# A change to a kernel

A Trainium2 kernel in raw Bass. Each change is traced through the code before it is run; then its result is given, and at the end why.

## The inputs

From the reference program:

~~~python
kernel_name = 'mk_gnn_resnorm_d2_gnn_r32_08b7fe'
_drawn_inputs = setup_inputs
def setup_inputs(seed: int=0):
    np.random.seed(seed)
    _w = jnp.asarray
    def _rec_inputs():
        import jax
        import jax.numpy as jnp
        _gk = jax.random.key(seed)
        x = -0.0002117 + 1 * jax.random.normal(jax.random.fold_in(_gk, 1), (3125, 256), jnp.float32)
        src = jax.random.randint(jax.random.fold_in(_gk, 2), (50000,), 0, 3125, jnp.int32)
        dst = jnp.minimum((3125 * jax.random.uniform(jax.random.fold_in(_gk, 3), (50000,)) ** 2.0).astype(jnp.int32), 99999)
        _o = jnp.argsort(dst, stable=True)
        src = src[_o]
        dst = dst[_o]
        edge_weight = jax.random.uniform(jax.random.fold_in(_gk, 12), (50000,), jnp.float32, 0.0, 1)
        return (x, src, dst, edge_weight)
    x, src, dst, edge_weight = _rec_inputs()
    def _L0_gnn_setup():
        import jax, jax.numpy as jnp
        import numpy as np
        N_NODES = 3125
        N_EDGES = 50000
        IN_FEATS = 256
        OUT_FEATS = 256
        key = jax.random.key(seed)
        k_h, k_norm, k_w, k_b, k_src, k_dst = jax.random.split(key, 6)
        stdv = 1.0 / np.sqrt(OUT_FEATS)
        return {'h': jax.random.normal(k_h, (N_NODES, IN_FEATS), dtype=jnp.float32), 'sym_norm': jax.random.uniform(k_norm, (N_EDGES,), dtype=jnp.float32), 'W': jax.random.uniform(k_w, (IN_FEATS, OUT_FEATS), dtype=jnp.float32, minval=-stdv, maxval=stdv), 'b': jax.random.uniform(k_b, (OUT_FEATS,), dtype=jnp.float32, minval=-stdv, maxval=stdv), 'src': jax.random.randint(k_src, (N_EDGES,), 0, N_NODES, dtype=jnp.int32), 'dst': jax.random.randint(k_dst, (N_EDGES,), 0, N_NODES, dtype=jnp.int32)}
    _L0_gnn_all = _L0_gnn_setup()
    _L0_gnn_in = {k: v for k, v in _L0_gnn_all.items() if k in ('W', 'b')}
    del _L0_gnn_all
    def _L1_gnn_setup():
        import jax, jax.numpy as jnp
        import numpy as np
        N_NODES = 50000
        N_EDGES = 25000
        HIDDEN = 256
        K_HOP = 3
        key = jax.random.key(seed)
        k1, k2, k3, k4 = jax.random.split(key, 4)
        x = jax.random.normal(k1, (N_NODES, HIDDEN), dtype=jnp.float32)
        W = jax.random.normal(k2, (K_HOP, HIDDEN, HIDDEN), dtype=jnp.float32) / jnp.sqrt(HIDDEN).astype(jnp.float32)
        b = jnp.zeros((K_HOP, HIDDEN), dtype=jnp.float32)
        src = jax.random.randint(k3, (N_EDGES,), 0, N_NODES, dtype=jnp.int32)
        dst = jax.random.randint(k4, (N_EDGES,), 0, N_NODES, dtype=jnp.int32)
        return {'x': x, 'W': W, 'b': b, 'src': src, 'dst': dst}
    _L1_gnn_all = _L1_gnn_setup()
    _L1_gnn_in = {k: v for k, v in _L1_gnn_all.items() if k in ('W', 'b')}
    del _L1_gnn_all
    return {'x': x, 'src': src, 'dst': dst, 'edge_weight': edge_weight, 'L0_gnn_W': _L0_gnn_in['W'], 'L0_gnn_b': _L0_gnn_in['b'], 'L1_gnn_W': _L1_gnn_in['W'], 'L1_gnn_b': _L1_gnn_in['b']}
def setup_inputs(seed=0):
    import zlib
    import numpy as np
    out = dict(_drawn_inputs(seed))
    spreads = {'L1_gnn_b': (0.0, 0.1)}
    factors = {'L0_gnn_b': 2.893}
    for name, (base, spread) in spreads.items():
        noise = np.random.default_rng([zlib.crc32(name.encode()), seed]).standard_normal(out[name].shape)
        drawn = base * np.exp(spread * noise) if base else spread * noise
        out[name] = jnp.asarray(drawn.astype(out[name].dtype))
    for name, factor in factors.items():
        out[name] = (out[name] * factor).astype(out[name].dtype)
    return out
~~~

## The kernel

This version passes the check below. Parts that the changes do not touch are left out, as marked.

~~~python
import concourse.bass as bass
from concourse import mybir
from contextlib import ExitStack
F32 = mybir.dt.float32
F16 = mybir.dt.float16
BF16 = mybir.dt.bfloat16
I32 = mybir.dt.int32
ALU = mybir.AluOpType
ACT = mybir.ActivationFunctionType
AX = mybir.AxisListType
P = 128
N, D, E = 3125, 256, 50000
HOPS = 3
NT = -(-N // P)
NLAST = N - (NT - 1) * P
NPAD = NT * P
HALVES = D // P
PARTS = 3
BC = 2
UB = 4
UC = UB * BC
NU = -(-E // (P * UC))
CH = NU * UC
SETS = 2
NPAIRS = NU // 2
assert NU == 2 * NPAIRS + 1
NB = NU * UB
W = 64
WB = 32
WA = 16
ND = 1536
GC = 512
GD = ND // GC
AW = ND + WA
ACCW = NPAD + W
MN = NT * WA
LEAD = 9
DENSE_UNITS = 9
GROUPS = ((0, 5), (5, 10), (10, 14), (14, 18), (18, 22), (22, NT))
EVACS = (4, 7, DENSE_UNITS)
CHOOSE = 3
NG = len(GROUPS)
MIN_UNITS = DENSE_UNITS + NG
PADU = NG + 1
HEAD = 21
TURN = 384
PAD_DST = 8000
EXACT = 256.0
SPREAD = 16
EPS = 1e-5
def gnn_program(nc, x, src_c, dst_c, wt_c, dst_r, w0, b0, w1, b1, out):
    ctx = ExitStack()
    with ctx:
        def sb(name, shape, dt):
            return ctx.enter_context(nc.sbuf_tensor(name, shape, dt))
        def ps(name, shape):
            return ctx.enter_context(nc.psum_tensor(name, shape, F32))
        def sem(name):
            return ctx.enter_context(nc.semaphore(name))
        stat_d = nc.dram_tensor("stat_d", (2, CH), F32).ap()
        x1_d = nc.dram_tensor("x1_d", (NPAD, D), F32).ap()
        hp_d = [nc.dram_tensor(f"hp_d{i}", (NPAD, PARTS * D), BF16).ap() for i in range(2)]
        src = sb("src", [P, CH + PADU * UC], I32)
# ... lines 64 to 72 left out
        KEY, SRCR, LOC, WT, SRCT = range(5)
# ... lines 74 to 81 left out
        scf = sb("scf", [P, 6 + NG], F32)
        scal = sb("scal", [P, 5 + NG], I32)
# ... lines 84 to 89 left out
        zcol = sb("zcol", [P, 1], F32)
# ... lines 91 to 97 left out
        A = sb("A", [P, NT, AW], BF16)
        hp = sb("hp", [P, NT, PARTS, D], BF16)
        acc = sb("acc", [P, HALVES, ACCW], F32)
        rows = sb("rows", [P, UC, PARTS * D], BF16)
        rows_f = rows[:, :, :].bitcast(F32)
        stage = sb("stage", [P, SETS * UC], I32)
        hot_1 = sb("hot_1", [P, UC, W], BF16)
        hp_flat = hp[:, :, :, :].rearrange("p q k d -> p (q k d)")
        at = [0]
        def in_hp(shape, dt):
            size = 1
            for n in shape[1:]:
                size *= n
            size *= 2 if dt in (F32, I32) else 1
            view = hp_flat[0:shape[0], at[0]:at[0] + size]
            at[0] += size
            return view if dt is BF16 else view.bitcast(dt)
        hot_m = in_hp([P, UC, MN], BF16).rearrange("p (k m) -> p k m", k=UC)
        hot_r = [in_hp([P, UC, P], BF16).rearrange("p (k m) -> p k m", k=UC) for _ in range(SETS)]
        hot_q = [in_hp([P, UC, NT], BF16).rearrange("p (k m) -> p k m", k=UC) for _ in range(SETS)]
        hot_w = [in_hp([P, UC, W], F32).rearrange("p (k m) -> p k m", k=UC) for _ in range(SETS)]
        share_a = in_hp([P, UC, MN], BF16).rearrange("p (k m) -> p k m", k=UC)
        srcq = in_hp([P, CH], F32)
        cbase = in_hp([P, CH], F32)
        cloc = in_hp([P, CH], F32)
        atab = in_hp([P, UC + CH], I32)
        bt1 = in_hp([P, NB], F32)
        second_rows = at[0]
        itmp = in_hp([P, CH], I32)
        wt = in_hp([P, CH], F32)
        RD = BC * BC * P
        drow_i = in_hp([NB // BC, RD], I32)
        drow = in_hp([NB // BC, RD], F32)
        at[0] = second_rows
        rows_2 = in_hp([P, UC, D], F32).rearrange("p (k d) -> p k d", k=UC)
        def row_slot(p, k):
            return rows_2[:, k, :] if p else rows_f[:, k, 0:D]
        norm = sb("norm", [P, 2, NT], F32)
        ring = sb("ring", [P, ACCW], F32)
        indeg = ring[0:1, :]
# ... lines 138 to 145 left out
        def xp_of(f):
            return xp_mid if 0 < f < HOPS else xp
        def vv_of(f):
            return vv_mid if 0 < f < HOPS else vv
# ... lines 150 to 158 left out
        def share_bank(f, i):
            return psG if i == 0 else psH
        def share(f, b):
            at = (b % 2) * HALVES * W
            bank = share_bank(f, b // 2) if f or b < 2 else psW[b - 2]
            return bank[:, at:at + HALVES * W].rearrange("p (h d) -> p h d", h=HALVES)
        def share_deg(f, b):
            at = 2 * HALVES * W + (b % 2) * W
            return share_bank(f, b // 2)[0:1, at:at + W]
        s_in = sem("s_in")
        s_inr = sem("s_inr")
        s_wts = sem("s_wts")
        s_iota = sem("s_iota")
        s_const = sem("s_const")
        s_hist = sem("s_hist")
        s_srow = sem("s_srow")
        s_sd = sem("s_sd")
        s_st = sem("s_st")
        s_scal = sem("s_scal")
        s_dve = sem("s_dve")
        s_tick = sem("s_tick")
# ... lines 180 to 187 left out
        s_evac = sem("s_evac")
        s_adda = sem("s_adda")
# ... lines 190 to 194 left out
        def phase_sems(f):
            first, last, name = f == 0, f == HOPS, f"f{f}"
            def only(use, what):
                return sem(f"{name}_{what}") if use else None
            return {
                "landed": [[sem(f"{name}_landed{p}_{b}") for b in range(UB)] for p in range(SETS)] if first
                else [sem(f"{name}_landed{b}") for b in range(UB)],
                "staged": sem(f"{name}_staged"),
                "hot": sem(f"{name}_hot"),
                "done": sem(f"{name}_done"),
                "added": sem(f"{name}_added"),
# ... lines 206 to 223 left out
        S = [phase_sems(f) for f in range(HOPS + 1)]
        EARLY = {
            "landed": [sem(f"early_landed{b}") for b in range(UB)],
            "staged": sem("early_staged"),
            "hot": sem("early_hot"),
            "done": sem("early_done"),
            "added": sem("early_added"),
            "degs": sem("early_degs"),
        }
        def tile_rows(t):
            return NLAST if t == NT - 1 else P
        def even_parts(t):
            even = tile_rows(t) // SPREAD * SPREAD
            return [r for r in ((0, even), (even, tile_rows(t))) if r[0] < r[1]]
        def rounds_of(eng):
            return eng.value_load(scal[0:1, 0:1], min_val=1, max_val=NPAD // WA + 1)
        def build_pairs_of(eng):
            return eng.value_load(scal[0:1, 1:2], min_val=1, max_val=NPAIRS)
        def first_unit_of(eng):
            return eng.value_load(scal[0:1, 2:3], min_val=0, max_val=NU - MIN_UNITS)
        def hop_units_of(eng):
            return eng.value_load(scal[0:1, 3:4], min_val=MIN_UNITS, max_val=NU)
        def group_units_of(eng):
            return [eng.value_load(scal[0:1, 5 + g:6 + g], min_val=DENSE_UNITS + 1 + g, max_val=NU + g)
                    for g in range(NG)]
        def extra_rounds_of(eng):
            return eng.value_load(scal[0:1, 4:5], min_val=0, max_val=NPAD // WA)
        def unit_at(first, i):
            return nc.s_assert_within(first + i, 0, NU + PADU - 1,
                                      skip_runtime_bounds_check_because="first + units = NU, and the tables are padded")
        def first_block_loops(eng, unit, ahead=None, after_build=None, after=None):
            eng.wait_ge(s_scal, 1)
            rounds = rounds_of(eng)
            nbp = build_pairs_of(eng)
            nbu = 2 * nbp + 1
            def pair(m, j, build):
                for p in (1, 0):
                    u = 2 * m + 2 - p
                    use = j * NPAIRS + m if p else j * (NPAIRS + 1) + m + 1
                    unit(u, p, use, j * NU + u, j * nbu + u if build else None)
            with eng.Fori(0, rounds) as j:
                if ahead:
                    ahead(j)
                unit(0, 0, j * (NPAIRS + 1), j * NU, j * nbu)
                with eng.Fori(0, nbp) as m:
                    pair(m, j, True)
                if after_build:
                    after_build(j * nbu + nbu, nbu)
                with eng.If(nbp < NPAIRS):
                    with eng.Fori(nbp, NPAIRS) as m:
                        pair(m, j, False)
                if after:
                    after(j * NU + NU)
        def free_at(first, q, b):
            return q * UB + UB + b + 1 if first else q * UB + b + 1
        def build_bank(b):
            return psA[b % 2][:, :].rearrange("p (c m) -> p c m", c=BC)[:, :, 0:MN]
        def col_sum(g):
            return (psA[1][0:1, 0:GC], psA[1][0:1, GC:2 * GC], psG[0:1, 0:GC])[g]
        def psD(g, h):
            return psA[g][:, h * GC:(h + 1) * GC] if g < 2 else psW[h][:, :]
        OPEN0, CLOSE0 = 11, 4
        PER0 = OPEN0 + CLOSE0
        CLEARS = 3
        ADDA = 1 + (UB - 1) * BC
        block = ctx.enter_context(nc.Block())
        @block.sync
        def _(sp):
            sp.dma_start(drow_i[:, :], dst_r).then_inc(s_inr, 16)
            sp.dma_start(src[:, 0:CH], src_c).then_inc(s_in, 16)
            sp.dma_start(dst_i[:, :], dst_c).then_inc(s_in, 16)
            sp.dma_start(wt[:, :], wt_c).then_inc(s_in, 16)
            sp.wait_ge(s_srow, 1)
            sp.dma_start(stat_d.rearrange("k (p j) -> p k j", j=BC * BC), srow[:, :, :]).then_inc(s_sd, 16)
            sp.wait_ge(s_sd, 16)
            sp.dma_start(stat[:, :, :], stat_d.unsqueeze(0).to_broadcast([P, 2, CH])).then_inc(s_st, 16)
            sp.dma_start(W0[:, :, :], w0.rearrange("(h p) n -> p h n", p=P)).then_inc(s_wts, 16)
            sp.dma_start(W1[:, :, :, :], w1.rearrange("k (h p) n -> p k h n", p=P)).then_inc(s_wts, 16)
            sp.dma_start(b0s[:, :], b0.unsqueeze(0)).then_inc(s_wts, 16)
            sp.dma_start(b1s[:, :, :], b1.unsqueeze(0).to_broadcast([P, HOPS, D])).then_inc(s_wts, 16)
            for f in range(HOPS + 1):
                s = S[f]
                last = f == HOPS
                source = x if f == 0 else x1_d
                slots = res if last else xin
                depth = slots.shape[1]
                def load(t):
                    k, n = t % depth, P if last else tile_rows(t)
                    if t >= depth:
                        sp.wait_ge(s["free"], t - depth + 1)
                    if t == NT - 1 and f == 0:
                        sp.wait_ge(s_const, 2)
                    sp.dma_start(slots[0:n, k, :], source[t * P:t * P + n, :]).then_inc(s["xin"][k], 16)
                if f == 0 or last:
                    for t in range(depth - 1):
                        load(t)
                for step in range(NT + 3):
                    t = step
                    if (f == 0 or last) and t < NT:
                        if t + depth - 1 < NT:
                            load(t + depth - 1)
                        if f == 0:
                            sp.wait_ge(s_xr, t + 1)
                            sp.dma_start(x1_d[t * P:(t + 1) * P, :], xr[:, t % 4, :]).then_inc(s["out"][t % 4], 16)
                        else:
                            sp.wait_ge(s["nrm"], t + 1)
                            for lo, hi in even_parts(t):
                                sp.dma_start(out[t * P + lo:t * P + hi, :],
                                             xp[lo:hi, t % 4, :]).then_inc(s["out"][t % 4], 16)
                    t = step - 3
                    if not last and t >= 0:
                        sp.wait_ge(s["low"], t + 1)
                        sp.dma_start(hp_d[f % 2][t * P:(t + 1) * P, :],
                                     hp[:, t, :, :].rearrange("p k d -> p (k d)")).then_inc(s["hpd"], 16)
                if f == 0 or last:
                    for k in range(4):
                        stored = sum(len(even_parts(t)) if last else 1 for t in range(k, NT, 4))
                        sp.wait_ge(s["out"][k], 16 * stored)
                if not last:
                    sp.wait_ge(s["hpd"], 16 * NT)
        @block.gpsimd
        def _(pool):
            pool.iota(iotm[:, :], [[1, MN]], base=0, channel_multiplier=0,
                      allow_small_or_imprecise_dtypes=True).then_inc(s_iota, 1)
            pool.iota(iotr[:, :], [[1, P]], base=0, channel_multiplier=0,
                      allow_small_or_imprecise_dtypes=True).then_inc(s_iota, 1)
            pool.iota(iotw[:, :], [[1, W]], base=0, channel_multiplier=0,
                      allow_small_or_imprecise_dtypes=True).then_inc(s_iota, 1)
            pool.iota(uidx[:, :], [[1, NU], [0, UB]], base=0, channel_multiplier=0,
                      allow_small_or_imprecise_dtypes=True).then_inc(s_iota, 1)
            pool.iota(upto[:, UB:], [[2, NPAIRS], [0, 2 * UB]], base=3, channel_multiplier=0,
                      allow_small_or_imprecise_dtypes=True).then_inc(s_iota, 1)
            pool.memset(acc[:, :, :], 0.0).then_inc(S[0]["added"], 1)
            pool.wait_ge(s_wts, 64)
            rest = vv[0:1, 0, :]
            nc.gpsimd.tensor_copy(b0p[:, 0, :], b0s[:, :]).then_inc(s_b0, 1)
            pool.wait_ge(s_b0, 1)
            nc.gpsimd.tensor_tensor(rest, b0s[:, :], b0p[:, 0, :], ALU.subtract).then_inc(s_b0, 1)
            pool.wait_ge(s_b0, 2)
            nc.gpsimd.tensor_copy(b0p[:, 1, :], rest).then_inc(s_b0, 1)
            pool.wait_ge(s_b0, 3)
            nc.gpsimd.tensor_tensor(b0p[:, 2, :], rest, b0p[:, 1, :], ALU.subtract).then_inc(s_b0, 1)
            def first_unit(u, p, use, q, qb):
                for b in range(UB):
                    pool.wait_ge(S[0]["staged"], q * UB + b + 1)
                    pool.sem_inc(s_tick, 1)
                    for c in range(BC):
                        k = b * BC + c
                        at = p * UC + k
                        pool.indirect_dma_start(row_slot(p, k), None, x,
                                                bass.IndirectOffsetOnAxis(ap=stage[:, at:at + 1], axis=0)
                                                ).then_inc(S[0]["landed"][p][b], 16)
            first_block_loops(pool, first_unit)
            for t in range(NT):
                pool.wait_ge(S[0]["nrm"], t + 1)
                if t >= 4:
                    pool.wait_ge(S[0]["out"][t % 4], 16 * (t // 4))
                if t >= 2:
                    pool.wait_ge(S[0]["low"], t - 1)
                nc.gpsimd.tensor_tensor(xr[:, t % 4, :], xp[:, t % 4, :], b1s[:, HOPS - 1, :],
                                        ALU.add).then_inc(s_xr, 1)
                done = t * P
                pool.memset(acc[:, :, done:ACCW if t == NT - 1 else done + P], 0.0).then_inc(S[1]["clear"], 1)
            pool.wait_ge(s_scal, 2)
            units = hop_units_of(pool)
            extra = extra_rounds_of(pool)
            early = pool.snap(extra * units)
            group_units = None
            for f in range(1, HOPS + 1):
                s, prev = S[f], S[f - 1]
                if f > 1:
                    pool.wait_ge(prev["lin"], HEAD)
                    pool.memset(acc[:, :, 0:HEAD * P], 0.0).then_inc(s["clear"], 1)
                    pool.wait_ge(prev["lin"], NT)
                    pool.memset(acc[:, :, HEAD * P:], 0.0).then_inc(s["clear"], 1)
                def hop_unit(r, q, e, opens=False):
                    for b in range(UB):
                        pool.wait_ge(r["staged"], e * UB + b + 1)
                        pool.wait_ge(r["done"], q * UB + b + 1)
                        if opens and b == 0:
                            pool.wait_ge(prev["hpd"], 16 * NT)
                        pool.sem_inc(s_tick, 1)
                        for c in range(BC):
                            k = b * BC + c
                            pool.indirect_dma_start(rows[:, k, :], None, hp_d[(f - 1) % 2],
                                                    bass.IndirectOffsetOnAxis(ap=stage[:, k:k + 1], axis=0)
                                                    ).then_inc(r["landed"][b], 16)
                with pool.If(extra > 0):
                    pool.wait_ge(prev["hpd"], 16 * NT)
# ... lines 413 to 419 left out
                if f == 1:
                    pool.wait_ge(s_scal, 3)
                    group_units = group_units_of(pool)
                with pool.Fori(DENSE_UNITS, group_units[NG - 1]) as i:
                    hop_unit(s, i, i)
        @block.scalar
        def _(act):
            act.wait_ge(s_const, 1)
            nc.scalar.copy(A[:, :, :].rearrange("p q d -> p (q d)").bitcast(F32),
                           zcol[:, 0:1].to_broadcast([P, NT * AW // 2])).then_inc(s_adda, 1)
            act.sem_inc(s_adda, ADDA - 1)
            act.sem_inc(s_evac, 2)
            act.wait_ge(s_in, 48)
            def evacuate(b, n):
                act.wait_ge(s_bld, n + 1 + UB)
                act.wait_ge(s_adda, n * BC + 1)
                slot = b * BC
                nc.scalar.copy(share_a[:, slot:slot + BC, :], build_bank(b)).then_inc(s_evac, 1)
            def first_unit(u, p, use, q, qb):
                first = isinstance(u, int)
                for b in range(UB):
                    act.wait_ge(S[0]["done"], free_at(first, q, b))
                    at = p * UC + b * BC
                    nc.scalar.copy(stage[:, at:at + BC],
                                   src[:, bass.ds(u * UC + b * BC, BC)]).then_inc(S[0]["staged"], 1)
                    if qb is not None and b == UB - 1:
                        evacuate(0, qb * UB)
                    elif qb is not None and not first:
                        evacuate(b + 1, (qb - 1) * UB + b + 1)
            def close_build(qb, nbu):
                for b in range(1, UB):
                    evacuate(b, (qb - 1) * UB + b)
            def clear():
                for bank in (psG, *psW):
                    nc.scalar.copy(bank[:, :], zcol[:, 0:1].to_broadcast([P, GC])).then_inc(s_clear, 1)
            def open_round(j):
                with act.If(j > 0):
                    act.wait_ge(S[0]["round"], j * PER0 + CLOSE0 + 1)
                    act.sem_inc(s_tick, 1)
                    clear()
                act.wait_ge(s_clear, j * CLEARS + CLEARS)
                act.sem_inc(s_tick, 1)
            act.wait_ge(s_const, 1)
            clear()
            first_block_loops(act, first_unit, ahead=open_round, after_build=close_build)
            act.wait_ge(s_deg, 1)
            nc.scalar.activation(norm[:, 0, :], norm[:, 0, :], ACT.Sqrt).then_inc(s_norm, 1)
            act.wait_ge(s_norm, 1)
            def tail(f, steps):
                s = S[f]
                last = f == HOPS
                xp, vv = xp_of(f), vv_of(f)
                for t in steps:
# ... lines 473 to 487 left out
                    if not last and 0 <= m < NT:
                        act.wait_ge(s["rem"], m + 1)
                        nc.scalar.copy(hp[:, m, 1, :], vv[:, m % 4, :]).then_inc(s["mid"], 1)
            tail(0, range(NT + 2))
            act.wait_ge(s_scal, 2)
            first, units = first_unit_of(act), hop_units_of(act)
            extra = extra_rounds_of(act)
            early = act.snap(extra * units)
            for f in range(1, HOPS + 1):
                s = S[f]
                def stage_block(r, i, b):
                    nc.scalar.copy(stage[:, b * BC:(b + 1) * BC],
                                   src[:, bass.ds(unit_at(first, i) * UC + b * BC, BC)]).then_inc(r["staged"], 1)
                def stage_first(r):
                    for b in range(UB):
                        stage_block(r, 0, b)
                def stage_ahead(r, i, q):
                    for b in range(UB):
                        act.wait_ge(r["landed"][b], (q * 16 + 16) * BC)
                        act.sem_inc(s_tick, 1)
                        stage_block(r, i + 1, b)
                with act.If(extra > 0):
                    with act.Fori(0, extra) as j:
                        stage_first(EARLY)
                        with act.Fori(0, units) as i:
                            stage_ahead(EARLY, i, early * (f - 1) + j * units + i)
                        act.wait_ge(EARLY["staged"], ((early + extra) * (f - 1) + (j + 1) * (units + 1)) * UB)
                        act.sem_inc(s_tick, 1)
                stage_first(s)
                with act.Fori(0, DENSE_UNITS) as i:
                    stage_ahead(s, i, i)
                if f == 1:
                    act.wait_ge(s_scal, 3)
                    group_units = group_units_of(act)
                at = DENSE_UNITS
# ... lines 523 to 531 left out
        def _(dve):
            chain = [0]
            def start(ins):
                chain[0] += 1
                ins.then_inc(s_dve, 1)
                return chain[0]
            def link(ins):
                dve.wait_ge(s_dve, start(ins))
            ops = {"ts": nc.vector.tensor_scalar, "tt": nc.vector.tensor_tensor,
                   "stt": nc.vector.scalar_tensor_tensor, "cp": nc.vector.tensor_copy,
                   "red": nc.vector.tensor_reduce, "set": nc.vector.memset,
                   "rec": nc.vector.reciprocal}
            def v(name, *args, **kw):
                link(ops[name](*args, **kw))
            def by_unit(tab):
                return tab[:, :].rearrange("p (u c) -> p u c", c=UC)
            def column(i):
                return edge_tab[:, :, i, :]
            def per_chunk(tab):
                return tab[:, :].unsqueeze(2).to_broadcast([P, NB, BC])
            def per_block(tab):
                return tab[:, :].rearrange("p (b c) -> p b c", c=BC)
            nc.vector.memset(zcol[:, :], 0.0).then_inc(s_const, 1)
            v("set", zeros[:, :], 0.0)
            v("set", ones[:, :], 1.0)
# ... lines 557 to 563 left out
            v("set", atab[:, 0:UC], 0)
            nc.vector.memset(xin[:, :, :], 0.0).then_inc(s_const, 1)
            dve.wait_ge(s_inr, 16)
            v("cp", drow[:, :], drow_i[:, :])
            rows_v = drow[:, :].rearrange("p (j e) -> p j e", j=BC * BC)
            v("red", srow[:, 0, :], rows_v, axis=AX.X, op=ALU.min)
            even = itmp[0:NB // BC, 0:BC * BC]
            v("cp", even, srow[:, 0, :])
            v("ts", even, even, -2, None, ALU.bitwise_and)
            v("cp", srow[:, 0, :], even)
            v("stt", drow[:, :], drow[:, :], float(NPAD), drow[:, :], ALU.is_lt, ALU.mult)
            nc.vector.tensor_reduce(srow[:, 1, :], rows_v, axis=AX.X, op=ALU.max).then_inc(s_srow, 1)
            dve.wait_ge(s_in, 48)
            v("cp", dst[:, :], dst_i[:, :])
            v("ts", itmp[:, :], src[:, 0:CH], P - 1, None, ALU.bitwise_and)
            v("cp", column(SRCR), by_unit(itmp))
            v("cp", column(WT), by_unit(wt))
            v("ts", itmp[:, :], src[:, 0:CH], 7, None, ALU.arith_shift_right)
            v("cp", srcq[:, :], itmp[:, :])
            v("ts", tmp[:, :], dst[:, :], float(NPAD), 64.0, ALU.is_ge, ALU.mult)
            v("tt", column(SRCT), by_unit(srcq), by_unit(tmp), ALU.add)
            dve.wait_ge(s_st, 16)
            dve.wait_ge(s_iota, 5)
            v("red", gbase[:, :], per_block(stat[:, 0, :]), axis=AX.X, op=ALU.min)
            v("cp", cbase[:, :], stat[:, 0, :])
            v("stt", bt1[:, :], gbase[:, :], float(ND), upto[:, :], ALU.is_lt, ALU.mult)
            v("red", scf[:, 1:2], bt1[:, :], axis=AX.X, op=ALU.max)
            v("ts", scf[:, 1:2], scf[:, 1:2], 3.0, None, ALU.max)
            v("ts", wstep[:, :], uidx[:, :], scf[:, 1:2], float(WB - W), ALU.is_lt, ALU.mult)
            v("ts", wstep[:, :], wstep[:, :], float(W), None, ALU.add)
            v("tt", tmp[:, :], stat[:, 1, :], stat[:, 0, :], ALU.subtract)
            v("red", bt0[:, :], per_block(tmp), axis=AX.X, op=ALU.max)
            v("ts", bt0[:, :], bt0[:, :], 1.0 / WA, None, ALU.mult)
            v("stt", bt0[:, :], wstep[:, :], float(WB), bt0[:, :], ALU.is_equal, ALU.mult)
# ... lines 598 to 608 left out
            v("ts", scf[:, 1:2], scf[:, 1:2], -1.0, 0.5, ALU.add, ALU.mult)
            nc.vector.tensor_copy(scal[:, 0:2], scf[:, 0:2]).then_inc(s_scal, 1)
            def open_block(j):
                with dve.If(j > 0):
                    run_chain(S[0]["round"], j * PER0, close_first)
                run_chain(S[0]["round"], j * PER0 + CLOSE0, open_first)
                dve.wait_ge(s_clear, j * CLEARS + CLEARS)
                dve.sem_inc(s_tick, 1)
            def run_chain(chained, done, steps):
                for i, make in enumerate(steps):
                    make().then_inc(chained, 1)
                    dve.wait_ge(chained, done + i + 1)
                dve.sem_inc(s_tick, 1)
            vec = nc.vector
# ... lines 623 to 643 left out
            def starts(tab, at, n, most):
                _, regs = nc.values_load_multi_w_load_instructions(
                    tab[0:1, bass.ds(at, n)], engines=[mybir.EngineType.DVE], min_val=0, max_val=most,
                    skip_runtime_bounds_check_because="the starts are clamped to it")
                return regs
            def add_gather(b, gst, q, width):
                dve.wait_ge(S[0]["done"], q * UB + SETS * UB + (1 if b < 2 else b) + 1)
                dve.wait_ge(S[0]["added"], q * UB + b + 1)
                win = acc[:, :, bass.ds(gst[b], width)]
                vec.tensor_tensor(win, win, share(0, b)[:, :, 0:width], ALU.add).then_inc(S[0]["added"], 1)
            def add_build(b, c, ast, n):
                if c == 0:
                    dve.wait_ge(s_evac, n + 3)
                dve.wait_ge(s_adda, n * BC + c + ADDA)
                win = A[:, :, bass.ds(ast[b * BC + c], WA)]
                vec.tensor_tensor(win, win, share_a[:, b * BC + c, :].rearrange("p (q d) -> p q d", d=WA),
                                  ALU.add).then_inc(s_adda, 1)
            def first_unit(u, p, use, q, qb):
                s = S[0]
                first = isinstance(u, int)
                width = W if qb is None else WB
                unit_tab = unit_tabs[p]
                vec.tensor_copy(unit_tab[:, :, :].rearrange("p i c -> p (i c)"),
                                edge_mem[:, bass.ds(u * 5 * UC, 5 * UC)]
                                ).then_inc(s_unit, 1)
                adds, builds = not first, not first and qb is not None
                gst = starts(gtab, u * UB, UB, NPAD) if adds else None
                ast = starts(atab, u * UC, UC, ND) if builds else None
                dve.wait_ge(s_unit, q + 1)
                def gather_add(b):
                    if adds:
                        add_gather(b, gst, q - 1, width)
                def build_add(b, c):
                    if builds:
                        add_build(b, c, ast, (qb - 1) * UB + b)
                for b in range(UB):
                    c0 = b * BC
                    dve.wait_ge(s["done"], free_at(first, q, b))
                    if qb is not None:
                        dve.wait_ge(s_bld, qb * UB + b + 1)
                    hot = hot_w[p][:, c0:c0 + BC, 0:width]
                    def spread(i, n):
                        return unit_tab[:, i, c0:c0 + BC].unsqueeze(2).to_broadcast([P, BC, n])
                    vec.tensor_tensor(hot, iotw[:, 0:width].unsqueeze(1).to_broadcast([P, BC, width]),
                                      spread(LOC, width), ALU.is_equal).then_inc(s_eq, 1)
                    if b >= 2:
                        build_add(b - 1, 0)
                    vec.tensor_tensor(hot_q[p][:, c0:c0 + BC, :], iotr[:, 0:NT].unsqueeze(1).to_broadcast([P, BC, NT]),
                                      spread(SRCT, NT), ALU.is_equal)
                    for c in range(BC):
                        k = c0 + c
                        last = vec.tensor_scalar(hot_r[p][:, k, :], iotr[:, :], unit_tab[:, SRCR, k:k + 1], None,
                                                 ALU.is_equal)
                        if qb is not None:
                            last = vec.tensor_scalar(hot_m[:, k, :], iotm[:, :], unit_tab[:, KEY, k:k + 1], None,
                                                     ALU.is_equal)
                        if c == 0:
                            dve.wait_ge(s_eq, q * UB + b + 1)
                            vec.tensor_tensor(hot, hot, spread(WT, width), ALU.mult)
                            if b >= 2:
                                build_add(b - 1, 1)
                    last.then_inc(s["hot"], 1)
                    if b == 1:
                        for i in range(2):
                            gather_add(i)
                            build_add(0, i)
                    elif b == 2:
                        gather_add(2)
                    elif b == 3:
                        build_add(3, 0)
                        gather_add(3)
                        build_add(3, 1)
            def close_build(qb, nbu):
                ast = starts(atab, nbu * UC, UC, ND)
                for b in range(UB):
                    for c in range(BC):
                        add_build(b, c, ast, (qb - 1) * UB + b)
            def first_close(q):
                gst = starts(gtab, NU * UB, UB, NPAD)
                for b in range(UB):
                    add_gather(b, gst, q - 1, W)
# ... lines 725 to 737 left out
            def choose_path():
                dve.wait_ge(s_vsum, 1)
                v("ts", thr[:, 1:2], psH[:, P:P + 1], 0.0, None, ALU.is_equal)
                v("ts", thr[:, 0:1], thr[:, 1:2], float(ND), None, ALU.mult)
                v("tt", scf[:, 2:3], scf[:, 2:3], thr[:, 1:2], ALU.mult)
                v("ts", scf[:, 3:4], scf[:, 2:3], -1.0, float(NU), ALU.mult, ALU.add)
                v("ts", scf[:, 4:5], scf[:, 0:1], -1.0, None, ALU.add)
                vec.tensor_copy(scal[:, 2:5], scf[:, 2:5]).then_inc(s_scal, 1)
# ... lines 746 to 814 left out
            PERH = len(select) + len(next_gather)
# ... lines 816 to 846 left out
                def hots(r, i, pair):
                    at = unit_at(first, i) * UC + pair * BC
                    n = 2 * BC
                    vec.tensor_tensor(hot_1[:, pair * BC:pair * BC + n, :],
                                      iotr[:, 0:W].unsqueeze(1).to_broadcast([P, n, W]),
                                      dsel_all[:, bass.ds(at, n)].unsqueeze(2).to_broadcast([P, n, W]),
                                      ALU.is_equal).then_inc(r["hot"], 1)
                def hop_unit(r, i, q):
                    gst = starts(gtab, unit_at(first, i) * UB + UB, UB, NPAD)
                    for pair in (0, 2):
                        dve.wait_ge(r["done"], q * UB + UB + pair + 2)
                        for b in (pair, pair + 1):
                            dve.wait_ge(r["added"], q * UB + UB + b)
                            win = acc[:, :, bass.ds(gst[b], W)]
                            vec.tensor_tensor(win, win, share(f, b), ALU.add).then_inc(r["added"], 1)
                            if f == 1:
                                dve.wait_ge(r["degs"], q * UB + UB + b)
                                win = indeg[:, bass.ds(gst[b], W)]
                                vec.tensor_tensor(win, win, share_deg(f, b), ALU.add).then_inc(r["degs"], 1)
                        hots(r, i + 1, pair)
                def hots_first(r):
                    for pair in (0, 2):
                        hots(r, 0, pair)
                def open_adds(r):
                    dve.sem_inc(r["added"], UB)
                    if f == 1:
                        dve.sem_inc(r["degs"], UB)
                def dense_out(g, to):
                    dve.wait_ge(s["added"], to * UB + UB)
                    dve.wait_ge(s["dense"], g + 1)
                    for h in range(HALVES):
                        win = acc[:, h, g * GC:(g + 1) * GC]
                        vec.scalar_tensor_tensor(win, psD(g, h), thr[:, 1:2], win, ALU.mult,
                                                 ALU.add).then_inc(s["aggr"], 1)
                    dve.wait_ge(s["aggr"], (g + 1) * HALVES)
# ... lines 882 to 924 left out
            pe.sem_inc(S[0]["done"], SETS * UB)
            def first_round(j):
                pe.wait_ge(s_clear, j * CLEARS + CLEARS)
                pe.wait_ge(S[0]["added"], j * NU * UB + 1)
            def first_unit(u, p, use, q, qb):
                s = S[0]
                first = isinstance(u, int)
                for b in range(UB):
                    slots = range(b * BC, (b + 1) * BC)
                    pe.wait_ge(s["hot"], q * UB + b + 1)
                    for k in slots:
                        mm(hist, hot_r[p][:, k, :], hot_q[p][:, k, :], start=False, stop=False)
                    if qb is not None:
                        pe.wait_ge(s_evac, qb * UB + b + 1)
                        for k in slots:
                            last = mm(psA[b % 2][:, (k - slots[0]) * GC:(k - slots[0]) * GC + MN], hot_r[p][:, k, :],
                                      hot_m[:, k, :], start=True, stop=True)
                        last.then_inc(s_bld, 1)
                    pe.wait_ge(s["landed"][p][b], (use * 16 + 16) * BC)
                    if not first and b != 1:
                        pe.wait_ge(s["added"], q * UB - 2 + max(b, 1))
                    width = W if qb is None else WB
                    for h in range(HALVES):
                        for k in slots:
                            last = mm(share(0, b)[:, h, 0:width], row_slot(p, k)[:, h * P:(h + 1) * P],
                                      hot_w[p][:, k, 0:width], start=k == slots[0], stop=k == slots[-1])
                    last.then_inc(s["done"], 1)
# ... lines 952 to 958 left out
            def lin(f, t, last_step):
                s = S[f]
                if t >= 2:
                    pe.wait_ge(s["free"] if f in (0, HOPS) else s["nrm"], t - 1)
                for h in range(HALVES):
                    lhs = acc[:, h, t * P:(t + 1) * P]
                    rhs = W1[:, f - 1, h, :] if f else W0[:, h, :]
                    last = mm(psW[t % 2][:, 0:D], lhs, rhs, start=h == 0, stop=last_step and h == HALVES - 1)
                return last
# ... lines 968 to 1012 left out
                def gather_unit(r, q, e):
                    landed = pe.snap((q * 16 + 16) * BC)
                    for b in range(UB):
                        gather_block(r, q, e, b, landed)
# ... lines 1017 to 1032 left out
                        pe.sem_inc(EARLY["done"], UB)
# ... lines 1034 to 1039 left out
                pe.sem_inc(s["done"], UB)
# ... lines 1041 to 1069 left out
def kernel(x, src, dst, edge_weight, L0_gnn_W, L0_gnn_b, L1_gnn_W, L1_gnn_b):
# ... lines 1071 to 1073 left out
    def padded(a, fill):
        return np.concatenate([np.asarray(a), np.full(CH * P - E, fill, np.asarray(a).dtype)])
    def columns(a):
        return np.ascontiguousarray(a.reshape(CH, P).T)
# ... lines 1078 to 1090 left out
    ins = [nc.dram_tensor(k + "_in", a.shape, mybir.dt.from_np(a.dtype), kind="ExternalInput").ap()
           for k, a in arrays.items()]
    out = nc.dram_tensor("out_0", (N, D), F32, kind="ExternalOutput").ap()
# ... lines 1094 to 1097 left out
~~~

## The check

Each version is built for the chip and then run in the instruction-level simulator with its race detector on. The run must end, and the outputs must be finite and agree with the reference within bounds. A version can fail by a data race, a semaphore race, a deadlock, NaN or inf, wrong values, a read of memory that it has not written, or a refusal by the build. The simulator fills memory that was never written with NaN and refuses most reads of bytes that still belong to an earlier tile.

## Change 1, to the kernel above

~~~diff
--- before.py
+++ after.py
@@ -112,8 +112,15 @@
             view = hp_flat[0:shape[0], at[0]:at[0] + size]
             at[0] += size
             return view if dt is BF16 else view.bitcast(dt)
+        RD = BC * BC * P
+        itmp = in_hp([P, CH], I32)
+        wt = in_hp([P, CH], F32)
+        drow_i = in_hp([NB // BC, RD], I32)
+        drow = in_hp([NB // BC, RD], F32)
+        prelude, at[0] = at[0], 0
         hot_m = in_hp([P, UC, MN], BF16).rearrange("p (k m) -> p k m", k=UC)
         hot_r = [in_hp([P, UC, P], BF16).rearrange("p (k m) -> p k m", k=UC) for _ in range(SETS)]
+        assert prelude <= at[0]
         hot_q = [in_hp([P, UC, NT], BF16).rearrange("p (k m) -> p k m", k=UC) for _ in range(SETS)]
         hot_w = [in_hp([P, UC, W], F32).rearrange("p (k m) -> p k m", k=UC) for _ in range(SETS)]
         share_a = in_hp([P, UC, MN], BF16).rearrange("p (k m) -> p k m", k=UC)
@@ -122,13 +129,6 @@
         cloc = in_hp([P, CH], F32)
         atab = in_hp([P, UC + CH], I32)
         bt1 = in_hp([P, NB], F32)
-        second_rows = at[0]
-        itmp = in_hp([P, CH], I32)
-        wt = in_hp([P, CH], F32)
-        RD = BC * BC * P
-        drow_i = in_hp([NB // BC, RD], I32)
-        drow = in_hp([NB // BC, RD], F32)
-        at[0] = second_rows
         rows_2 = in_hp([P, UC, D], F32).rearrange("p (k d) -> p k d", k=UC)
         def row_slot(p, k):
             return rows_2[:, k, :] if p else rows_f[:, k, 0:D]
@@ -167,6 +167,7 @@
             return share_bank(f, b // 2)[0:1, at:at + W]
         s_in = sem("s_in")
         s_inr = sem("s_inr")
+        s_src = sem("s_src")
         s_wts = sem("s_wts")
         s_iota = sem("s_iota")
         s_const = sem("s_const")
@@ -238,7 +239,7 @@
         def rounds_of(eng):
             return eng.value_load(scal[0:1, 0:1], min_val=1, max_val=NPAD // WA + 1)
         def build_pairs_of(eng):
-            return eng.value_load(scal[0:1, 1:2], min_val=1, max_val=NPAIRS)
+            return eng.value_load(scal[0:1, 1:2], min_val=2, max_val=NPAIRS)
         def first_unit_of(eng):
             return eng.value_load(scal[0:1, 2:3], min_val=0, max_val=NU - MIN_UNITS)
         def hop_units_of(eng):
@@ -251,7 +252,7 @@
         def unit_at(first, i):
             return nc.s_assert_within(first + i, 0, NU + PADU - 1,
                                       skip_runtime_bounds_check_because="first + units = NU, and the tables are padded")
-        def first_block_loops(eng, unit, ahead=None, after_build=None, after=None):
+        def first_block_loops(eng, unit, ahead=None, after_build=None, after=None, peel=False):
             eng.wait_ge(s_scal, 1)
             rounds = rounds_of(eng)
             nbp = build_pairs_of(eng)
@@ -265,7 +266,9 @@
                 if ahead:
                     ahead(j)
                 unit(0, 0, j * (NPAIRS + 1), j * NU, j * nbu)
-                with eng.Fori(0, nbp) as m:
+                if peel:
+                    pair(0, j, True)
+                with eng.Fori(1 if peel else 0, nbp) as m:
                     pair(m, j, True)
                 if after_build:
                     after_build(j * nbu + nbu, nbu)
@@ -290,7 +293,7 @@
         @block.sync
         def _(sp):
             sp.dma_start(drow_i[:, :], dst_r).then_inc(s_inr, 16)
-            sp.dma_start(src[:, 0:CH], src_c).then_inc(s_in, 16)
+            sp.dma_start(src[:, 0:CH], src_c).then_inc(s_src, 16)
             sp.dma_start(dst_i[:, :], dst_c).then_inc(s_in, 16)
             sp.dma_start(wt[:, :], wt_c).then_inc(s_in, 16)
             sp.wait_ge(s_srow, 1)
@@ -353,7 +356,18 @@
                       allow_small_or_imprecise_dtypes=True).then_inc(s_iota, 1)
             pool.iota(upto[:, UB:], [[2, NPAIRS], [0, 2 * UB]], base=3, channel_multiplier=0,
                       allow_small_or_imprecise_dtypes=True).then_inc(s_iota, 1)
-            pool.memset(acc[:, :, :], 0.0).then_inc(S[0]["added"], 1)
+            def gather_unit(p, q):
+                for b in range(UB):
+                    pool.wait_ge(S[0]["staged"], q * UB + b + 1)
+                    pool.sem_inc(s_tick, 1)
+                    for c in range(BC):
+                        k = b * BC + c
+                        at = p * UC + k
+                        pool.indirect_dma_start(row_slot(p, k), None, x,
+                                                bass.IndirectOffsetOnAxis(ap=stage[:, at:at + 1], axis=0)
+                                                ).then_inc(S[0]["landed"][p][b], 16)
+            for p in range(SETS):
+                gather_unit(p, p)
             pool.wait_ge(s_wts, 64)
             rest = vv[0:1, 0, :]
             nc.gpsimd.tensor_copy(b0p[:, 0, :], b0s[:, :]).then_inc(s_b0, 1)
@@ -363,17 +377,15 @@
             nc.gpsimd.tensor_copy(b0p[:, 1, :], rest).then_inc(s_b0, 1)
             pool.wait_ge(s_b0, 3)
             nc.gpsimd.tensor_tensor(b0p[:, 2, :], rest, b0p[:, 1, :], ALU.subtract).then_inc(s_b0, 1)
-            def first_unit(u, p, use, q, qb):
-                for b in range(UB):
-                    pool.wait_ge(S[0]["staged"], q * UB + b + 1)
-                    pool.sem_inc(s_tick, 1)
-                    for c in range(BC):
-                        k = b * BC + c
-                        at = p * UC + k
-                        pool.indirect_dma_start(row_slot(p, k), None, x,
-                                                bass.IndirectOffsetOnAxis(ap=stage[:, at:at + 1], axis=0)
-                                                ).then_inc(S[0]["landed"][p][b], 16)
-            first_block_loops(pool, first_unit)
+            pool.wait_ge(s_scal, 1)
+            with pool.Fori(0, rounds_of(pool)) as j:
+                with pool.If(j > 0):
+                    for p in range(SETS):
+                        gather_unit(p, j * NU + p)
+                gather_unit(0, j * NU + 2)
+                with pool.Fori(1, NPAIRS) as m:
+                    gather_unit(1, j * NU + 2 * m + 1)
+                    gather_unit(0, j * NU + 2 * m + 2)
             for t in range(NT):
                 pool.wait_ge(S[0]["nrm"], t + 1)
                 if t >= 4:
@@ -424,27 +436,28 @@
                     hop_unit(s, i, i)
         @block.scalar
         def _(act):
+            act.wait_ge(s_src, 16)
+            nc.scalar.copy(stage[:, :], src[:, 0:SETS * UC]).then_inc(S[0]["staged"], SETS * UB)
             act.wait_ge(s_const, 1)
-            nc.scalar.copy(A[:, :, :].rearrange("p q d -> p (q d)").bitcast(F32),
-                           zcol[:, 0:1].to_broadcast([P, NT * AW // 2])).then_inc(s_adda, 1)
-            act.sem_inc(s_adda, ADDA - 1)
-            act.sem_inc(s_evac, 2)
-            act.wait_ge(s_in, 48)
+            nc.scalar.copy(acc[:, :, :].rearrange("p h n -> p (h n)"),
+                           zcol[:, 0:1].to_broadcast([P, HALVES * ACCW])).then_inc(S[0]["added"], 1)
             def evacuate(b, n):
                 act.wait_ge(s_bld, n + 1 + UB)
                 act.wait_ge(s_adda, n * BC + 1)
                 slot = b * BC
                 nc.scalar.copy(share_a[:, slot:slot + BC, :], build_bank(b)).then_inc(s_evac, 1)
+            def stage_block(u, p, q, b):
+                act.wait_ge(S[0]["done"], free_at(isinstance(u, int) and u == 0, q, b))
+                at = p * UC + b * BC
+                nc.scalar.copy(stage[:, at:at + BC],
+                               src[:, bass.ds(u * UC + b * BC, BC)]).then_inc(S[0]["staged"], 1)
             def first_unit(u, p, use, q, qb):
-                first = isinstance(u, int)
                 for b in range(UB):
-                    act.wait_ge(S[0]["done"], free_at(first, q, b))
-                    at = p * UC + b * BC
-                    nc.scalar.copy(stage[:, at:at + BC],
-                                   src[:, bass.ds(u * UC + b * BC, BC)]).then_inc(S[0]["staged"], 1)
+                    if not isinstance(u, int) or u >= SETS:
+                        stage_block(u, p, q, b)
                     if qb is not None and b == UB - 1:
                         evacuate(0, qb * UB)
-                    elif qb is not None and not first:
+                    elif qb is not None and not (isinstance(u, int) and u == 0):
                         evacuate(b + 1, (qb - 1) * UB + b + 1)
             def close_build(qb, nbu):
                 for b in range(1, UB):
@@ -457,11 +470,17 @@
                     act.wait_ge(S[0]["round"], j * PER0 + CLOSE0 + 1)
                     act.sem_inc(s_tick, 1)
                     clear()
+                    for p in range(SETS):
+                        for b in range(UB):
+                            stage_block(p, p, j * NU + p, b)
                 act.wait_ge(s_clear, j * CLEARS + CLEARS)
                 act.sem_inc(s_tick, 1)
-            act.wait_ge(s_const, 1)
             clear()
-            first_block_loops(act, first_unit, ahead=open_round, after_build=close_build)
+            nc.scalar.copy(A[:, :, :].rearrange("p q d -> p (q d)").bitcast(F32),
+                           zcol[:, 0:1].to_broadcast([P, NT * AW // 2])).then_inc(s_adda, 1)
+            act.sem_inc(s_adda, ADDA - 1)
+            act.sem_inc(s_evac, 2)
+            first_block_loops(act, first_unit, ahead=open_round, after_build=close_build, peel=True)
             act.wait_ge(s_deg, 1)
             nc.scalar.activation(norm[:, 0, :], norm[:, 0, :], ACT.Sqrt).then_inc(s_norm, 1)
             act.wait_ge(s_norm, 1)
@@ -573,7 +592,8 @@
             v("cp", srow[:, 0, :], even)
             v("stt", drow[:, :], drow[:, :], float(NPAD), drow[:, :], ALU.is_lt, ALU.mult)
             nc.vector.tensor_reduce(srow[:, 1, :], rows_v, axis=AX.X, op=ALU.max).then_inc(s_srow, 1)
-            dve.wait_ge(s_in, 48)
+            dve.wait_ge(s_src, 16)
+            dve.wait_ge(s_in, 32)
             v("cp", dst[:, :], dst_i[:, :])
             v("ts", itmp[:, :], src[:, 0:CH], P - 1, None, ALU.bitwise_and)
             v("cp", column(SRCR), by_unit(itmp))
@@ -588,7 +608,7 @@
             v("cp", cbase[:, :], stat[:, 0, :])
             v("stt", bt1[:, :], gbase[:, :], float(ND), upto[:, :], ALU.is_lt, ALU.mult)
             v("red", scf[:, 1:2], bt1[:, :], axis=AX.X, op=ALU.max)
-            v("ts", scf[:, 1:2], scf[:, 1:2], 3.0, None, ALU.max)
+            v("ts", scf[:, 1:2], scf[:, 1:2], 5.0, None, ALU.max)
             v("ts", wstep[:, :], uidx[:, :], scf[:, 1:2], float(WB - W), ALU.is_lt, ALU.mult)
             v("ts", wstep[:, :], wstep[:, :], float(W), None, ALU.add)
             v("tt", tmp[:, :], stat[:, 1, :], stat[:, 0, :], ALU.subtract)
~~~

### Trace

1. The diff, in order.
 - `itmp`, `wt`, `drow_i`, `drow` move from over `rows_2` to over `hot_m`/`hot_r`, with an assert.
 - A new semaphore `s_src` takes the `src` load, leaving two loads on `s_in`.
 - The minimum of `build_pairs_of` becomes 2; `first_block_loops` gains `peel`.
 - Pool: the `acc` memset goes, two gather units run before the `b0` split, and the unit loop is written out.
 - Scalar: one copy fills all of `stage` (`staged` +8). It zeroes `acc` (`added` +1), then runs `clear()`, then zeroes `A`. Staging of units 0 and 1 of later rounds moves to `open_round`.
 - Vector: waits `s_src` 16 and `s_in` 32; the clamp 3.0 becomes 5.0.

2. Layout. CH = 392, NB = 196, RD = 512. In BF16 elements: `itmp` 784, `wt` 784, `drow_i` 1024, `drow` 1024, so prelude = 3616. `hot_m` is 8*400 = 3200 and two `hot_r` are 2048, so `at[0]` is 5248 and the assert holds. Later offsets do not move, because the old code also reset to `second_rows` before `rows_2`. `rows_2` ends where it did. No buffer grows.

3. Can `hot_m` or `hot_r` overwrite live prelude data? Their writers are Vector instructions in `first_unit`, which come after the whole prelude on the same engine. The prelude's readers go through `v`, whose `link` waits on each completion. The `srow[:, 1, :]` reduce is unchained, but later chained instructions follow it on the strict FIFO queue, and `s_srow` feeds the `s_st` chain that Vector waits for. The loads into `wt` and `drow_i` are closed by `s_in` 32 and `s_inr` 16. PE reads these buffers only after `hot`. No overlap in time is left.

4. Are the `s_in` counts right? `dst_i` and `wt` give 16 each, so 32 requires both full counts. `src` is alone on `s_src`, and 16 means it has landed. Scalar dropped `s_in` 48 but reads only `src`, under `s_src`. Vector waits for both semaphores before reading `src` and `dst_i`. Closed.

5. Early gathers. `stage` has SETS*UC = 16 columns, and `src[:, 0:16]` holds units 0 and 1. Columns 0–7 serve p = 0 and 8–15 serve p = 1, matching `at = p * UC + k`. `staged` becomes 8. Pool's `gather_unit(0, 0)` waits 1..4 and `gather_unit(1, 1)` waits 5..8, all met by that copy's completion. Destinations are `rows_f` and `rows_2`. The first is a tensor of its own; the second no longer lies over `itmp`, `wt` or `drow`, and no printed prelude write reaches it. This is why the missing `s_scal` wait is harmless here.

6. Is `.then_inc(S[0]["staged"], SETS * UB)` legal on a compute instruction? The Trainium skill's overview says that compute semaphores increment by 1 and DMA semaphores by 16. The kernel's other printed compute increments are 1, with bulk amounts through `sem_inc`, as in `act.sem_inc(s_adda, ADDA - 1)`. That sentence can be a usage convention or a builder rule, and no printed line shows a check. Semantically the value 8 is exactly what the waits need. It stays as a residual risk of refusal.

7. Counts for unit 2. Act: `stage_block(2, 0, 2, b)` is not first and waits `done` ≥ 2*4+b+1 = 9+b. PE starts `done` at 8, and unit 0 block b raises it to 9+b, so the slot is free. Its increments bring `staged` to 9..12, and Pool's `gather_unit(0, 2)` waits 9..12. `landed[0][b]` is then at use 1, and PE waits (1*16+16)*2 = 64, which is two gathers of two DMAs. A middle trip, m = 10: Pool issues q 21 on p = 1 and 22 on p = 0, as `pair` does. Last, m = 23: q 47 and 48. That is 24 + 25 = 49 units. Matches.

8. Peeling on Scalar. `unit(0, …)` skips staging and evacuates only `evacuate(0, qb*UB)`, as before. `pair(0, j, True)` with u = 1 skips staging but evacuates b+1 of the previous unit for b = 0..2, as the register form did. u = 2 stages. `Fori(1, nbp)` then has nbp-1 ≥ 1 trips. Vector and PE still use `Fori(0, nbp)`: the same number of units and the same `nbu`.

9. The clamp. `scf` ≥ 5 gives (5-1)*0.5 = 2, agreeing with `min_val=2`; the largest, 49, gives 24. `wstep` is computed after the clamp, so widths and round counts see the same value. About 70% of edges fall below 1536, so the true value is near 35 and the clamp does not bind.

10. Later rounds, j ≥ 1. `open_round` waits on `round`, clears, then stages p = 0 with q = 49j: `free_at(True)` = 196j+4+b+1, which is unit 48 of the previous round finishing block b. For p = 1, q = 49j+1: 196j+4+b+1 again, stricter than unit 47. Could that wait hang? It needs only previous-round PE work, while the `round` wait already follows the previous round's close. Pool's `If(j > 0)` then waits `staged` at 196j+1..196j+8, and Scalar supplies exactly 8 before unit 2. No cycle.

11. `acc` zeroing by Scalar. `zcol` is ready by `s_const` 1. The flattened view is 2*3264 = 6528 FP32 per partition, an SBUF write legal for Scalar. Vector's first `add_gather` (q argument 0) waits `added` ≥ 1 and PE's `first_round` also waits 1, so the count that Pool used to give now comes from Scalar. Pool's later memsets of `acc` follow `nrm`, after all first-block work.

12. `A` zeroing now follows `clear()`. `add_build` waits n*BC+c+7, and the total before any add is 1+6 = 7, so the copy itself must finish. `s_evac` still starts at 2. `clear()` uses `zcol` after the same `s_const` wait. Delay only.

13. Could Pool stall before serving someone? Its early gathers need only `s_src` and Scalar's first copy, and the iotas that Vector waits on are issued before them. `s_wts` needs `s_srow`, which Vector produces without Pool's gathers. No cycle.

14. `phase_sems`, `gather_block` and `tail` are partly left out; the verdict does not lean on them. The riskiest new access is the early gather into `rows_2`, closed by moving the prelude over `hot_m`/`hot_r` and by `staged`. The only open doubt is the increment of 8. The forecast is that the version passes.

Verdict before the run: it passes the check (chance of passing: 77 in 100).

### Result

The version passed the check. It also gave the right result on a Trainium2 chip.

## Why change 1 passed

A near version failed with a data race:

~~~text
RaceCondition: Single-core race (core 0)
WRITE(hp) without proper synchronization with prior op READ(hp) which is DVE instruction #17, but this WRITE is only synchronized with DVE instructions through #0. The current op is SDMA packets on SWDGE queue 0 (qPoolDynamic) engines 0,1,2,3,4,5,6,7,8,9,10,11,12,13,14,15 (#8 on engine 0).
Prior Instruction I-4217 : DVE TensorCopy wait:S[s_dve]>=14 out=[dt.float32@srow_set:[[8, 98], [1, 4]]] in=[dt.int32@hp_set+7220:[[9600, 98], [1, 4]]]  update:S[s_dve]++1
[cut]
~~~

From that version to this one:

~~~diff
--- before.py
+++ after.py
@@ -113,6 +113,13 @@
             at[0] += size
             return view if dt is BF16 else view.bitcast(dt)
+        RD = BC * BC * P
+        itmp = in_hp([P, CH], I32)
+        wt = in_hp([P, CH], F32)
+        drow_i = in_hp([NB // BC, RD], I32)
+        drow = in_hp([NB // BC, RD], F32)
+        prelude, at[0] = at[0], 0
         hot_m = in_hp([P, UC, MN], BF16).rearrange("p (k m) -> p k m", k=UC)
         hot_r = [in_hp([P, UC, P], BF16).rearrange("p (k m) -> p k m", k=UC) for _ in range(SETS)]
+        assert prelude <= at[0]
         hot_q = [in_hp([P, UC, NT], BF16).rearrange("p (k m) -> p k m", k=UC) for _ in range(SETS)]
         hot_w = [in_hp([P, UC, W], F32).rearrange("p (k m) -> p k m", k=UC) for _ in range(SETS)]
@@ -123,11 +130,4 @@
         atab = in_hp([P, UC + CH], I32)
         bt1 = in_hp([P, NB], F32)
-        second_rows = at[0]
-        itmp = in_hp([P, CH], I32)
-        wt = in_hp([P, CH], F32)
-        RD = BC * BC * P
-        drow_i = in_hp([NB // BC, RD], I32)
-        drow = in_hp([NB // BC, RD], F32)
-        at[0] = second_rows
         rows_2 = in_hp([P, UC, D], F32).rearrange("p (k d) -> p k d", k=UC)
         def row_slot(p, k):
~~~

The risky place is the gather into `row_slot(1, k)`, that is `rows_2`. Before the change every gather stood behind `eng.wait_ge(s_scal, 1)` in `first_block_loops`, which follows the Vector prelude, so `itmp`, `wt`, `drow_i` and `drow` could lie over `rows_2`. Now `for p in range(SETS): gather_unit(p, p)` runs early: its printed waits are only for `staged`, met by a Scalar copy that waits only for `s_src`.

The near version kept the old overlay. Its message names a DVE TensorCopy reading int32 at `hp_set+7220`, 98 rows of 4. Counted out, `second_rows` is 14440 two-byte elements, or 7220 int32. That is the start of both `itmp` and `rows_2`, so the reader is `v("cp", srow[:, 0, :], even)`. The unsynchronized writer is on `qPoolDynamic`: likely the gather of p = 1.

This version allocates the four buffers first, then resets `at[0]` to 0. They take 3616 elements under `hot_m` and `hot_r`, which end at 5248; `assert prelude <= at[0]` fixes that bound. Those two are written by Vector in `first_unit`, after the prelude on its own queue with chained waits. The rule that a write needs proper synchronization with the last read of the same bytes comes from the message.

The trace in hindsight. Steps 2, 3 and 5 decided it: the prelude buffers leave `rows_2`, fit in 3616 of 5248 elements, and are overwritten first by later Vector work. The result settles the doubt in step 6: the build accepted `.then_inc(S[0]["staged"], SETS * UB)` on a Scalar copy, and the chip run was right. Step 5 rested on printed writes only, since lines that declare other buffers are left out; the passing run found no race there. Step 8's claim about Vector and PE leans on calls not printed, though `peel` defaults to False.

To carry over. When a DMA is issued earlier by dropping a wait, list every buffer laid over its destination, and check that the last reader of each is still ordered before the write or that the buffer has moved under a later writer on the reader's own chain.
